# A change to a kernel

A Trainium2 kernel in raw Bass. Each change is traced through the code before it is run; then its result is given, and at the end why.

## The inputs

From the reference program:

~~~python
kernel_name = 'mk_gnn_preln_d4_gnn_r8_f17e12'
~~~

The reference program's inputs, by name, type and shape:

~~~text
x: float32 [256, 768]
src: int32 [4352]
dst: int32 [4352]
edge_type_3: int32 [4352]
edge_type_4: int32 [4352]
L0_gnn_query_embs: float32 [8, 64, 768]
L0_gnn_W_rel1: float32 [3, 768, 768]
L0_gnn_W_root1: float32 [768, 768]
L0_gnn_b1: float32 [768]
L0_gnn_W_rel2: float32 [3, 768, 768]
L0_gnn_W_root2: float32 [768, 768]
L0_gnn_b2: float32 [768]
L0_gnn_Wg: float32 [768, 1536]
L0_gnn_bg: float32 [768]
L0_gnn_Wq: float32 [768, 1536]
L0_gnn_bq: float32 [768]
L1_gnn_W1: float32 [4, 768, 768]
L1_gnn_root1: float32 [768, 768]
L1_gnn_b1: float32 [768]
L1_gnn_W2: float32 [4, 768, 768]
L1_gnn_root2: float32 [768, 768]
L1_gnn_b2: float32 [768]
L1_gnn_W3: float32 [4, 768, 768]
L1_gnn_root3: float32 [768, 768]
L1_gnn_b3: float32 [768]
L2_gnn_W1: float32 [768, 256]
L2_gnn_a_src1: float32 [4, 64]
L2_gnn_a_dst1: float32 [4, 64]
L2_gnn_b1: float32 [256]
L2_gnn_W2: float32 [256, 256]
L2_gnn_a_src2: float32 [1, 256]
L2_gnn_a_dst2: float32 [1, 256]
L2_gnn_b2: float32 [256]
L2_gnn_Wm1: float32 [256, 256]
L2_gnn_bm1: float32 [256]
L2_gnn_Wm2: float32 [256, 768]
L2_gnn_bm2: float32 [768]
L3_gnn_W1: float32 [768, 768]
L3_gnn_a_src1: float32 [8, 96]
L3_gnn_a_dst1: float32 [8, 96]
L3_gnn_b1: float32 [768]
L3_gnn_W2: float32 [768, 768]
L3_gnn_a_src2: float32 [1, 768]
L3_gnn_a_dst2: float32 [1, 768]
L3_gnn_b2: float32 [768]
~~~

## The kernel

This version passes the check below. Parts that the changes do not touch are left out, as marked.

~~~python
from contextlib import ExitStack
import concourse.bass as bass
from concourse import mybir
P = 128
N = 256
NT = N // P
F = 768
KC = F // P
FH = F // 2
E = 4352
EC = E // P
B, L = 8, 64
NB = N // B
LH = L // 2
R3, R4 = 3, 4
PACK = 4608.0
MID = 2048.0
ROUND = 1.5 * 2.0 ** 23
ZU = 2
FOLDED = [s % 5 in (1, 3) for s in range(KC * B)]
STEPS = KC * B
NU = 33
NEG = -1.0e30
EPS = 1e-5
SLOPE = 0.2
F32, F32R, BF16 = mybir.dt.float32, mybir.dt.float32r, mybir.dt.bfloat16
I32, I16 = mybir.dt.int32, mybir.dt.int16
ALU, ACT, AX = mybir.AluOpType, mybir.ActivationFunctionType, mybir.AxisListType
C_IOTA, C_P, C_P64, C_P32 = 0, N, N + 1, N + 2
C_ALL = N + 3
SLOTS = 8
PSLOTS = 3
SELK = 8
BIAS_ROWS = 4
GAT = [(4, 64, 0, 256, 0), (1, 256, 512, 768, 256), (8, 96, 1024, 1792, 768), (1, 768, 2560, 3328, 1536)]
GB_M1, GB_M2 = 512, 2304
PROJ = [(6, 256, 0, 30), (2, 256, 1536, 30), (2, 256, 2048, 30), (2, 768, 2560, 30), (6, 768, 0, 31), (6, 768, 0, 32)]
PTILE = [0, 3, 4, 5, 6, 9, 12]
class Chain:
    def __init__(self, eng, sem):
        self.eng, self.sem, self.n = eng, sem, 0
    def step(self, ins):
        self.n += 1
        ins.then_inc(self.sem, 1)
        self.eng.wait_ge(self.sem, self.n)
def build(nc, x, ei, qT, consts, brows, gbias, gavec, W, out):
    ctx = ExitStack()
    with ctx:
        at = [nc.sbuf_base]
        def place(size):
            o = (at[0] + 31) // 32 * 32
            at[0] = o + size
            return o
        def sb(name, shape, dt, off=None):
            size = 1
            for s in shape[1:]:
                size *= s
            size *= {F32: 4, F32R: 4, I32: 4, BF16: 2, I16: 2}[dt]
            o = place(size) if off is None else off
            return nc.alloc_sbuf_tensor_at(name, shape, dt, offset=o)
        def sem(name):
            return ctx.enter_context(nc.semaphore(name))
        ps = ctx.enter_context(nc.psum_tensor("ps", [P, 8, 512], F32))
# ... lines 64 to 69 left out
        H = sb("h", [P, NT, F], F32)
        t_off = place(6144)
        qiT = sb("qi_t", [P, KC, N], F32, t_off)
        A3 = sb("a3", [P, NT, R3, N], F32R)
        A4i = sb("a4_i", [P, NT, R4, N], I16)
# ... lines 75 to 77 left out
        X = sb("x", [P, NT, F], F32)
        ident = sb("ident", [P, P], F32)
# ... lines 80 to 84 left out
        Bias = sb("bias", [P, 2 * F], F32R)
# ... lines 86 to 88 left out
        HG = sb("hg", [P, B // 2, F], F32R, z_off)
        QG = sb("qg", [P, B, F], F32R, z_off + 4 * F * B // 2)
# ... lines 91 to 99 left out
        OH = sb("onehot_src", [P, SLOTS, N], BF16, g_off)
        V = sb("onehot_dst", [P, SLOTS, 3 * N], BF16, g_off + 2 * SLOTS * N)
# ... lines 102 to 106 left out
        Hh = sb("h_hi", [P, NT, F], F32R, g_off)
        Hl = sb("h_lo", [P, NT, F], F32R, g_off + 6144)
        PR = sb("prod", [P, PSLOTS, 2048], F32, g_off)
        alpha = sb("alpha", [P, NT, F], F32, g_off + 12288)
        tq = sb("tanh_q", [P, NT, F], F32, g_off + 18432)
        A4 = sb("a4", [P, NT, R4, N], F32R, z_off)
        hau = sb("h_aug", [P, 1568], F32, z_off)
        MR = sb("max_rows", [64, N], F32R, z_off + 6400)
        av = sb("a_vec", [P, 4096], F32, z_off + 8192)
        cnt = sb("count", [P, 2, NT, N], F32, z_off + 24576)
# ... lines 117 to 119 left out
        AR = sb("logit_rows", [64, 2, N], F32R, z_off + 34816)
# ... lines 121 to 129 left out
        s_chain = sem("s_chain")
# ... lines 131 to 133 left out
        s_H, s_hhi, s_h = sem("s_H"), sem("s_hhi"), sem("s_h")
# ... lines 135 to 137 left out
        s_fold, s_brow, s_off, s_rv, s_a4t, s_a4 = (
            sem(n) for n in ("s_fold", "s_brow", "s_off", "s_rv", "s_a4t", "s_a4"))
# ... lines 140 to 142 left out
        s_gate1, s_gate2 = sem("s_gate1"), sem("s_gate2")
        s_z, s_sig, s_mul, s_add, s_red = sem("s_z"), sem("s_sig"), sem("s_mul"), sem("s_add"), sem("s_red")
        s_qihi, s_qilo, s_tr, s_tanh, s_alpha = (sem(n) for n in ("s_qihi", "s_qilo", "s_tr", "s_tanh", "s_alpha"))
        s_x2, s_res, s_gv = sem("s_x2"), sem("s_res"), sem("s_gv")
        s_cntT, s_cnt = sem("s_cntT"), sem("s_cnt")
# ... lines 148 to 153 left out
        def nodes(ap):
            return ap.rearrange("(t p) f -> p t f", p=P)
        def two_banks(nt):
            return ps[:, 2 * nt:2 * nt + 2, 0:FH]
        def halves(ap):
            return ap.rearrange("p (h f) -> p h f", h=2)
        def tile3(j):
            return ps[:, 4 + j, :].rearrange("p (k n) -> p k n", k=2)
        def head_views(g):
            hn, c = GAT[g][:2]
            w = hn * N
            hv = hau[:, 0:NT * hn * (c + 1)].rearrange("p (t h c) -> p t h c", t=NT, h=hn)
            return hn, c, w, (w + 511) // 512, hv
        def logit_banks(g, t):
            wide = GAT[g][0] * N > 1024
            return (4, 0) if wide else (4 + 2 * t, 2 * t)
        def wait_out(eng, group, t, U):
            if t == 0:
                eng.wait_ge(s_out, group + 1)
            else:
                eng.wait_ge(s_used, 3 * U + 3)
        @block.sync
        def _(sp):
            def load_slab(U, j):
                sp.dma_start(Wr[:, j, :], W[U, :, j, :] if isinstance(U, int)
                             else W[bass.DynSlice(U, 1), :, j, :].rearrange("o p f -> p (o f)")).then_inc(s_raw[j], 16)
            sp.dma_start(const_in[:], consts).then_inc(s_const, 16)
            sp.dma_start(bias_in[:], brows).then_inc(s_bias, 16)
# ... lines 182 to 192 left out
        def _(pool):
            ch = Chain(pool, s_pchain)
            def w_lo(U):
                for j in range(3):
                    w_lo_slab(U, j)
            def w_lo_slab(U, j):
                pool.wait_ge(s_whi, 3 * U + (j + 1))
                pool.tensor_tensor(Wl[:, j, :], Wr[:, j, :], Wh[:, j, :], ALU.subtract).then_inc(s_wlo, 1)
            def rstd(n):
                pool.wait_ge(s_var, n + 1)
                pool.tensor_tensor(small[:, 48:50], small[:, 44:46], mhalf[:], ALU.pow).then_inc(s_rstd, 1)
# ... lines 204 to 207 left out
            def equal(out_, count, rest_, col):
                return pool.tensor_scalar(out_, count.broadcast_to(rest_), const_in[:, col:col + 1], None, ALU.is_equal)
# ... lines 210 to 212 left out
            equal(selb[:], num[:, 0:SELK].unsqueeze(2), [P, SELK, P], C_P32)
            pool.tensor_scalar(ident[:], num, const_in[:, C_P:C_P + 1], None, ALU.is_equal).then_inc(s_cst, 1)
            w_lo(0)
            rstd(0)
            for b in range(2):
                equal(SELn[:, b, :].rearrange("p (n l) -> p n l", l=LH), num[:, b * NB:(b + 1) * NB].unsqueeze(2),
                      [P, NB, LH], C_P64)
            for h in range(2):
                ins = equal(SELl[:, h, :].rearrange("p (n l) -> p n l", l=LH),
                            num[:, h * LH:(h + 1) * LH].unsqueeze(1), [P, NB // 2, LH], C_P64)
            ins.then_inc(s_cst, 1)
            w_lo(1)
            with pool.Fori(0, 2) as i:
                for v in range(1, 6):
                    w_lo(7 * i + (1 + v))
                for f in range(KC):
                    for b in range(B):
                        st = f * B + b
                        if f in (1, 2, 3) and b == 2:
                            w_lo_slab(7 * i + 7, f - 1)
                        if f in (3, 5) and b == 5:
                            w_lo_slab(7 * i + 8, (f - 3) // 2)
                        pool.wait_ge(s_mul, ZU * (STEPS * i + (st + 1)))
                        sums = PR[:, st % PSLOTS, 0:1024]
                        ins = pool.tensor_tensor(sums, sums, PR[:, st % PSLOTS, 1024:2048], ALU.add)
                        if FOLDED[st]:
                            ins.then_inc(s_fold, 1)
                            pool.wait_ge(s_fold, sum(FOLDED) * i + sum(FOLDED[:st + 1]))
                            s3 = sums.rearrange("p (n l) -> p n l", l=LH)
                            ins = pool.tensor_tensor(s3[:, :, 0:LH // 2], s3[:, :, 0:LH // 2], s3[:, :, LH // 2:LH], ALU.add)
                        ins.then_inc(s_add, 1)
                w_lo_slab(7 * i + 8, 2)
            rstd(1)
# ... lines 246 to 249 left out
            def attention(g):
# ... lines 251 to 259 left out
                z3 = zb[:, 0, 0:w].rearrange("p (h n) -> p h n", h=hn)
                pool.tensor_tensor(z3, z3, cnt[:, loop, 0, :].unsqueeze(1).broadcast_to([P, hn, N]),
                                   ALU.mult).then_inc(g_p0, 1)
            pool.wait_ge(s_gv, 32)
# ... lines 264 to 273 left out
        def _(act):
            ch = Chain(act, s_achain)
            def copy(o, i):
                return act.activation(o, i, ACT.Copy)
            def w_hi_slab(U, j, first=False):
                act.wait_ge(s_raw[j], 16 * U + 16)
                if not first:
                    act.wait_ge(s_used, 3 * U + (j - 2))
                copy(Wh[:, j, :], Wr[:, j, :]).then_inc(s_whi, 1)
            def w_hi_piece(U, j, n):
                if n == 0:
                    act.wait_ge(s_raw[j], 16 * U + 16)
                    act.wait_ge(s_used, 3 * U + (j - 2))
                c = slice(n * F, (n + 1) * F)
                ins = copy(Wh[:, j, c], Wr[:, j, c])
                if n == 1:
                    ins.then_inc(s_whi, 1)
            def w_hi(U, first=False):
                for j in range(3):
                    w_hi_slab(U, j, first)
            def yt_hi(T, slot, scaled=None):
                for j in range(3):
                    if scaled is None:
                        act.wait_ge(s_yt, T + (j + 1))
                    else:
                        act.wait_ge(s_scale, scaled + (j + 1))
                    copy(YTh[:, slot, 2 * j:2 * j + 2, :], tile3(j)).then_inc(s_ythi, 1)
            def relu_norm(n, h_sem):
                act.wait_ge(s_norm, 2 * n + 2)
                for t in range(NT):
                    act.activation(H[:, t, :], H[:, t, :], ACT.Relu).then_inc(h_sem, 1)
            def h_hi(n):
                act.wait_ge(s_H, n)
                for t in range(NT):
                    copy(Hh[:, t, :], H[:, t, :]).then_inc(s_hhi, 1)
# ... lines 309 to 312 left out
            for t in range(2):
                copy(YTh[:, t, :, :], qTf[:, :, t * N:(t + 1) * N]).then_inc(s_qhi, 1)
            w_hi(0, first=True)
            relu_norm(0, s_H)
            for t in range(2):
                for u in range(NT):
                    if t == 0:
                        act.wait_ge(s_out, u + 1)
                    else:
                        wait_out(act, 2, u, 0)
                    for g in range(2):
                        copy(halves(QG[0:64, 4 * t + 2 * u + g, :]), ps[64 * g:64 * g + 64, 2 * u:2 * u + 2, 0:FH]
                             ).then_inc(s_qghi, 1)
                if t == 0:
                    act.wait_ge(s_acount, 1)
                    copy(A4t[:], A4i[:]).then_inc(s_a4t, 1)
                    h_hi(2)
                    w_hi_slab(1, 0)
            for j in (1, 2):
                w_hi_slab(1, j)
            with act.Fori(0, 2) as i:
                yt_hi(15 * i, 0)
                for v in range(4):
                    if v < 3:
                        yt_hi(None, (v + 1) % 2, 9 * i + 3 * v)
                    w_hi(7 * i + (2 + v))
                for t in range(NT):
                    wait_out(act, 3 * i + 3, t, 7 * i + 4)
                    act.activation(halves(H[:, t, :]), two_banks(t), ACT.Relu).then_inc(s_H, 1)
                yt_hi(15 * i + 12, 0)
                w_hi(7 * i + 6)
                def hg_hi(pair):
                    if pair % 2 == 0:
                        wait_out(act, 3 * i + 4, pair // 2, 7 * i + 5)
                    r = 64 * (pair % 2)
                    copy(halves(HG[0:64, pair, :]), ps[r:r + 64, 2 * (pair // 2):2 * (pair // 2) + 2, 0:FH]
                         ).then_inc(s_hghi, 1)
                hg_hi(0)
                hg_hi(1)
                for f in range(KC):
                    for b in range(B):
                        st = f * B + b
                        if st in (1, 3):
                            hg_hi(2 + st // 2)
                        for k in range(2 * ZU):
                            act.wait_ge(s_z, 2 * ZU * STEPS * i + (2 * ZU * st + k + 1))
                            act.activation(ps[:, 4 + k, :], ps[:, 4 + k, :], ACT.Sigmoid).then_inc(s_sig, 1)
                        if f in (1, 2, 3) and b < 2:
                            w_hi_piece(7 * i + 7, f - 1, b)
                        if f in (3, 5) and b in (3, 4):
                            w_hi_piece(7 * i + 8, (f - 3) // 2, b - 3)
                        if f > 0 and b == 2:
                            act.wait_ge(s_red, STEPS * i + B * f)
                            copy(YTh[:, 1, f - 1, :], qiT[:, f - 1, :]).then_inc(s_qihi, 1)
                act.wait_ge(s_red, STEPS * i + STEPS)
                copy(YTh[:, 1, KC - 1, :], qiT[:, KC - 1, :]).then_inc(s_qihi, 1)
                act.wait_ge(s_tr, i + 1)
                tflat = ps[:, 4:7, :].rearrange("p b n -> p (b n)")
                for t in range(NT):
                    act.activation(tq[:, t, :], tflat[:, t * F:(t + 1) * F], ACT.Tanh).then_inc(s_tanh, 1)
                for t in range(NT):
                    wait_out(act, 3 * i + 5, t, 7 * i + 7)
                    act.activation(halves(alpha[:, t, :]), two_banks(t), ACT.Sigmoid).then_inc(s_alpha, 1)
                w_hi_slab(7 * i + 8, 2)
                h_hi(4 * i + 6)
            act.wait_ge(s_h, 6)
            act.dma_start(av[:], gavec.partition_broadcast(P)).then_inc(s_gv, 16)
            act.dma_start(gb[:], gbias.partition_broadcast(P)).then_inc(s_gv, 16)
            copy(A4[:], A4i[:]).then_inc(s_a4, 1)
            relu_norm(1, s_H)
            h_hi(12)
            with act.Fori(0, 2) as i:
                yt_hi(15 * i + 30, 0)
                for v in range(5):
                    if v < 4:
                        yt_hi(None, (v + 1) % 2, 12 * i + (18 + 3 * v))
                    w_hi(5 * i + (16 + v))
                for t in range(NT):
                    wait_out(act, i + 9, t, 5 * i + 19)
                    act.activation(halves(H[:, t, :]), two_banks(t), ACT.Relu).then_inc(s_H, 1)
                h_hi(2 * i + 14)
            yt_hi(60, 0)
            for v in range(5):
                if v < 4:
                    yt_hi(None, (v + 1) % 2, 42 + 3 * v)
                w_hi(26 + v)
            relu_norm(2, p_H)
            def proj_hi(q):
                for j in range(PTILE[q + 1] - PTILE[q]):
                    act.wait_ge(p_t, PTILE[q] + j + 1)
                    copy(YTh[:, 0, 2 * j:2 * j + 2, :], tile3(j)).then_inc(p_hi, 1)
            def gat(g, q):
                hn, c, _, _, _ = GAT[g]
                hv = hau[:, 0:NT * hn * (c + 1)].rearrange("p (t h c) -> p t h c", t=NT, h=hn)
                for t in range(NT):
                    act.wait_ge(p_out, 2 * q + t + 1)
                    if hn * c == F:
                        src = two_banks(t)
                        if hn == 1:
                            dst = halves(hv[:, t, 0, 0:c])
                            copy(dst, src).then_inc(g_h, 1)
                        else:
                            for u in range(2):
                                ins = copy(hv[:, t, 4 * u:4 * u + 4, 0:c],
                                           ps[:, 2 * t + u, 0:FH].rearrange("p (h c) -> p h c", c=c))
                            ins.then_inc(g_h, 1)
                    else:
                        copy(hv[:, t, :, 0:c], ps[:, 2 * t, 0:hn * c].rearrange("p (h c) -> p h c", c=c)).then_inc(g_h, 1)
                w, nb = hn * N, (hn * N + 511) // 512
# ... lines 422 to 435 left out
            act.wait_ge(p_out, 8)
            w_hi(31, first=True)
            relu_norm(3, p_H)
            proj_hi(4)
            gat(2, 4)
            w_hi(32, first=True)
            act.wait_ge(g_el, 2)
            act.activation(elu_t[:], elu_t[:], ACT.Exp).then_inc(g_ex2, 1)
# ... lines 444 to 446 left out
        def _(pe):
            def parts(slot, k, t, Wk, cols=((0, 0, FH), (1, FH, FH))):
                out_ = []
                for Y, Wx in ((YTh, Wh), (YTh, Wl), (YTl, Wh)):
                    for bank, c0, w in cols:
                        out_.append((ps[:, 2 * t + bank, 0:w], Y[:, slot, k, t * P:(t + 1) * P], Wk(Wx, c0, w)))
                return out_
            def slab_chunk(k):
                return lambda Wx, c0, w: Wx[:, k // 2, (k % 2) * F + c0:(k % 2) * F + c0 + w]
            def bias_mm(row, slot):
                for t in range(NT):
                    for h in range(2):
                        if isinstance(slot, int):
                            rhs = Bias[:, slot * F + h * FH:slot * F + (h + 1) * FH]
                        else:
                            rhs = Bias[:, bass.DynSlice(slot * F + h * FH, FH)]
                        pe.matmul(ps[:, 2 * t + h, 0:FH], selb[:, row, :], rhs, start=True, stop=False)
            def product(U, slot, ready, bias, release=True, fresh=False):
                if bias is not None:
                    bias_mm(*bias)
                def chunks(j, t, end):
                    for k in (2 * j, 2 * j + 1):
                        for n, (o, a, b_) in enumerate(parts(slot, k, t, slab_chunk(k))):
                            mm = pe.matmul(o, a, b_, start=(fresh and k == 0 and n < 2),
                                           stop=(end and k == KC - 1 and n >= 4))
                    return mm
                for j in range(3):
                    pe.wait_ge(s_wlo, 3 * U + (j + 1))
                    if ready is not None:
                        pe.wait_ge(s_ytlo, ready + (j + 1))
                    for t in range(NT):
                        mm = chunks(j, t, last_unit[0])
                        if last_unit[0] and j == 2 and (t == 0 or not release):
                            mm.then_inc(s_out, 1)
                    if release:
                        mm.then_inc(s_used, 1)
            last_unit = [False]
            def transposed(src, sem_, src_ready, count, chunks=KC):
                for t in range(NT):
                    pe.wait_ge(src_ready, count - (1 - t))
                    for j in range(chunks // 2):
                        for kk in range(2):
                            k = 2 * j + kk
                            ins = pe.transpose(ps[:, 4 + j, kk * N + t * P:kk * N + (t + 1) * P],
                                               src[:, t, k * P:(k + 1) * P], ident[:])
                        if t == NT - 1:
                            ins.then_inc(sem_, 1)
            def aggregate(A, r, prev):
                for j in range(3):
                    pe.wait_ge(s_ytlo, prev + (j + 1))
                    for kk in range(2):
                        k = 2 * j + kk
                        n = 0
                        for t in range(NT):
                            for Hx in (Hh, Hl):
                                ins = pe.matmul(ps[:, 4 + j, kk * N:(kk + 1) * N], Hx[:, t, k * P:(k + 1) * P],
                                                A[:, t, r, :], start=(n == 0), stop=(n == 3))
                                n += 1
                    ins.then_inc(s_yt, 1)
            def count_chunk(slot, last, ready):
                pe.wait_ge(s_oh, ready)
                for t in range(NT):
                    for u in range(2):
                        ins = pe.matmul(ps[:, 4 + 2 * t + u, 0:FH], OH[:, slot, t * P:(t + 1) * P],
                                        V[:, slot, u * FH:(u + 1) * FH], start=False, stop=last)
                ins.then_inc(s_adj, 1)
# ... lines 513 to 515 left out
            def count_group(i):
                for u in range(SLOTS):
                    count_chunk(u, False, SLOTS * i + (u + 1))
# ... lines 519 to 522 left out
            pe.wait_ge(s_qlo, 1)
            product(0, 0, None, (3, 1), release=False)
            with pe.Fori(2, EC // SLOTS) as i:
                count_group(i)
# ... lines 527 to 529 left out
            pe.wait_ge(s_qglo, 4)
            product(0, 1, None, (3, 1))
            last_unit[0] = False
            pe.wait_ge(s_acount, 1)
            for r, bank, c in ((0, 4, 0), (1, 4, N), (2, 5, 0)):
                for t in range(NT):
                    ins = pe.matmul(ps[:, bank, c:c + N], ones[:], A3[:, t, r, :], start=(t == 0), stop=(t == 1))
            pe.wait_ge(s_a4t, 1)
            for r in range(R4):
                for t in range(NT):
                    ins = pe.matmul(ps[:, 6 + r // 2, (r % 2) * N:(r % 2 + 1) * N], ones[:], A4t[:, t, r, :],
                                    start=(t == 0), stop=(t == 1))
            ins.then_inc(s_deg, 1)
            pe.wait_ge(s_rinv, 1)
            pe.wait_ge(s_cst, 2)
            with pe.Fori(0, 2) as i:
                T = 15 * i
                U = 7 * i + 1
                transposed(H, s_yt, s_H, 4 * i + 2)
                pe.wait_ge(s_h, 2 * i + 2)
                aggregate(A3, 0, T)
                pe.wait_ge(s_qglo, 8)
                for v in range(4):
                    last_unit[0] = v == 3
                    product(U + v, v % 2, T + 3 * v, (0, i) if v == 0 else None)
                    if v < 2:
                        aggregate(A3, v + 1, T + 3 * (v + 1))
                transposed(H, s_yt, s_H, 4 * i + 4)
                last_unit[0] = True
                product(U + 4, 0, T + 12, None, fresh=True)
                last_unit[0] = False
                def gate_arguments(f, b, u):
                    k = ZU * (f * B + b) + u
                    if k >= ZU:
                        pe.wait_ge(s_mul, ZU * STEPS * i + (k - 1))
                    for h in range(2):
                        pe.matmul(ps[:, 4 + 2 * u + h, :], HG[:, b // 2, f * P:(f + 1) * P],
                                  SELn[:, b % 2, h * 512:(h + 1) * 512], start=True, stop=False)
                    for h in range(2):
                        pe.matmul(ps[:, 4 + 2 * u + h, :], QG[:, b, f * P:(f + 1) * P], SELl[:, u, :],
                                  start=False, stop=True).then_inc(s_z, 1)
                for f in range(KC):
                    hq = [m for kk in range(2) for t in range(NT) for m in parts(0, 2 * f + kk, t, slab_chunk(2 * f + kk))] \
                        if f < 3 else []
                    qq = [m for t in range(NT) for m in parts(1, f - 1, t, slab_chunk(f - 1))] if f > 0 else []
                    for b in range(B):
                        st = f * B + b
                        if f == 0:
                            pe.wait_ge(s_hglo, 4 * i + (b // 2 + 1))
                        gate_arguments(f, b, 0)
                        if f < 3 and (f > 0 or b >= 4):
                            if b == (4 if f == 0 else 0):
                                pe.wait_ge(s_wlo, 3 * (U + 5) + (f + 1))
                            if (f, b) == (0, 4):
                                pe.wait_ge(s_hglo, 4 * i + 4)
                                bias_mm(1, i)
                            for o, a, b_ in hq[3 * b:3 * b + 3] if f > 0 else hq[6 * (b - 4):6 * (b - 4) + 6]:
                                mm = pe.matmul(o, a, b_, start=False, stop=False)
                            if b == B - 1:
                                mm.then_inc(s_used, 1)
                        if f > 0 and b >= 4:
                            if b == 4:
                                pe.wait_ge(s_wlo, 3 * (U + 6) + ((f - 1) // 2 + 1))
                                pe.wait_ge(s_qilo, 6 * i + f)
                            for o, a, b_ in qq[3 * (b - 4):3 * (b - 4) + 3]:
                                mm = pe.matmul(o, a, b_, start=False, stop=False)
                            if b == B - 1 and f in (2, 4):
                                mm.then_inc(s_used, 1)
                        gate_arguments(f, b, 1)
                pe.wait_ge(s_mul, ZU * STEPS * i + ZU * STEPS)
                pe.wait_ge(s_red, STEPS * i + STEPS)
                tflat = ps[:, 4:7, :].rearrange("p b n -> p (b n)")
                for t in range(NT):
                    for f in range(KC):
                        ins = pe.transpose(tflat[:, t * F + f * P:t * F + (f + 1) * P],
                                           qiT[:, f, t * P:(t + 1) * P], ident[:])
                ins.then_inc(s_tr, 1)
                pe.wait_ge(s_wlo, 3 * (U + 6) + 3)
                pe.wait_ge(s_qilo, 6 * i + 6)
                for t in range(NT):
                    for n, (o, a, b_) in enumerate(parts(1, KC - 1, t, slab_chunk(KC - 1))):
                        mm = pe.matmul(o, a, b_, start=False, stop=(n >= 4))
                    mm.then_inc(s_out if t == 0 else s_used, 1)
            def layer1(i, last):
                T = 15 * i + 30
                U = 5 * i + 15
                transposed(H, s_yt, s_H, 2 * i + 12)
                if last:
                    pe.wait_ge(s_cnt, 1)
                    for t in range(NT):
                        for u in range(NT):
                            ins = pe.transpose(ps[:, 7, t * N + u * P:t * N + (u + 1) * P],
                                               cnt[:, 1, u, t * P:(t + 1) * P], ident[:])
                    ins.then_inc(s_cntT, 1)
                else:
                    pe.wait_ge(s_a4, 1)
                pe.wait_ge(s_h, 2 * i + 8)
                aggregate(A4, 0, T)
                for v in range(5):
                    last_unit[0] = v == 4
                    product(U + v, v % 2, T + 3 * v, ((3, 0) if last else (2, i)) if v == 0 else None)
                    if v < 3:
                        aggregate(A4, v + 1, T + 3 * (v + 1))
                last_unit[0] = False
            with pe.Fori(0, 2) as i:
                layer1(i, False)
            layer1(2, True)
            def project(q):
                chunks, w, off, unit = PROJ[q]
                if q > 0:
                    pe.wait_ge(p_lo, PTILE[q])
                transposed(H, p_t, p_H, 2 * q + 2, chunks)
                cols = ((0, 0, w),) if w <= 512 else ((0, 0, FH), (1, FH, FH))
                pe.wait_ge(s_wlo, 3 * unit + 3)
                for k in range(chunks):
                    if k % 2 == 0:
                        pe.wait_ge(p_lo, PTILE[q] + k // 2 + 1)
                    for t in range(NT):
                        ms = parts(0, k, t, lambda Wx, c0, n: Wx[:].rearrange("p j f -> p (j f)")[:, off + k * w + c0:off + k * w + c0 + n], cols)
                        for n, (o, a, b_) in enumerate(ms):
                            mm = pe.matmul(o, a, b_, start=(k == 0 and n < len(cols)),
                                           stop=(k == chunks - 1 and n >= 2 * len(cols)))
                        if k == chunks - 1:
                            mm.then_inc(p_out, 1)
# ... lines 654 to 657 left out
                def bank_of(base, h):
                    return ps[:, base + h // 2, (h % 2) * N:(h % 2 + 1) * N]
# ... lines 660 to 722 left out
        def _(dve):
            ch = Chain(dve, s_chain)
            TT = dve.tensor_tensor
            def norm_stats(src):
                for t in range(NT):
                    for h in range(2):
                        ins = dve.bn_stats(small[:, 12 * t + 6 * h:12 * t + 6 * h + 6], src[:, t, h * FH:(h + 1) * FH])
                ch.step(ins)
                for t in range(NT):
                    ins = dve.bn_aggr(small[:, 24 + 2 * t:26 + 2 * t],
                                      small[:, 12 * t:12 * t + 12])
                ch.step(ins)
                mv = small[:, 24:28].rearrange("p (t s) -> p t s", t=NT)
                dve.tensor_scalar(small[:, 44:46], mv[:, :, 1], EPS, None, ALU.add).then_inc(s_var, 1)
            def norm_apply(src, n):
                dve.wait_ge(s_rstd, n + 1)
                for t in range(NT):
                    dve.tensor_scalar(H[:, t, :], src[:, t, :], small[:, 24 + 2 * t:25 + 2 * t], small[:, 48 + t:49 + t],
                                      ALU.subtract, ALU.mult).then_inc(s_norm, 1)
            def h_lo(n):
                for t in range(NT):
                    dve.wait_ge(s_hhi, n + (t + 1))
                    TT(Hl[:, t, :], H[:, t, :], Hh[:, t, :], ALU.subtract).then_inc(s_h, 1)
            def yt_lo_tile(T, slot, j):
                dve.wait_ge(s_ythi, T + (j + 1))
                TT(YTl[:, slot, 2 * j:2 * j + 2, :], tile3(j), YTh[:, slot, 2 * j:2 * j + 2, :],
                   ALU.subtract).then_inc(s_ytlo, 1)
            def yt_root(T):
                for j in range(3):
                    yt_lo_tile(T, 0, j)
            def yt_relation(T, slot, deg, r, nth):
                dve.reciprocal(rinv[:], deg[:, r, :]).then_inc(s_rv, 1)
                dve.wait_ge(s_rv, nth)
                for j in range(4):
                    if j < 3:
                        dve.wait_ge(s_yt, T + (j + 1))
                        TT(tile3(j), tile3(j), rinv[:].unsqueeze(1).broadcast_to([P, 2, N]),
                           ALU.mult).then_inc(s_scale, 1)
                    if j > 0:
                        yt_lo_tile(T, slot, j - 1)
# ... lines 763 to 769 left out
            for k, col, t0 in ((2, 2, 0), (3, 3, 0), (4, 3, 2)):
                ch.step(dve.tensor_scalar(tmp, edge_i[:, col, :], float(t0 + 1), PACK, ALU.is_equal, ALU.mult))
                ch.step(dve.scalar_tensor_tensor(out=ef(k), in0=edge_i[:, col, :], scalar=float(t0), in1=tmp,
                                                 op0=ALU.is_equal, op1=ALU.add))
            def onehots(c, slot, wait):
                if wait is not None:
                    dve.wait_ge(s_adj, wait)
                col = lambda k: (edge_f[:, k, c:c + 1] if isinstance(c, int) else edge_f[:, k, bass.DynSlice(c, 1)])
                dve.tensor_scalar(OH[:, slot, :], iota[:], col(0), None, ALU.is_equal)
                for k in range(3):
                    ins = dve.tensor_scalar(V[:, slot, k * N:(k + 1) * N], iota[:], col(1), col(2 + k),
                                            ALU.is_equal, ALU.mult)
                ins.then_inc(s_oh, 1)
# ... lines 783 to 797 left out
            def qg_lo(t):
                for k in range(4 * t, 4 * t + 4):
                    u, g = k % 4 // 2, k % 2
                    dve.wait_ge(s_qghi, k + 1)
                    TT(halves(QG[64:128, k, :]), ps[64 * g:64 * g + 64, 2 * u:2 * u + 2, 0:FH], halves(QG[0:64, k, :]),
                       ALU.subtract).then_inc(s_qglo, 1)
# ... lines 804 to 812 left out
            ch.step(dve.tensor_scalar(other[:], other[:], ROUND, -ROUND, ALU.add, ALU.add))
            dve.tensor_scalar(A3[:, :, 1, :], other[:, :, 0:N], MID, None, ALU.add)
            for k in range(2):
                dve.tensor_scalar(A4i[:, :, 2 * k + 1, :], other[:, :, (k + 1) * N:(k + 2) * N], MID, None, ALU.add)
            for t in range(NT):
                for k in range(3):
                    lo = k * N
                    while lo < (k + 1) * N:
                        hi = min((k + 1) * N, (lo // FH + 1) * FH)
                        dst = A3[:, t, 0, lo - k * N:hi - k * N] if k == 0 else A4i[:, t, 2 * (k - 1), lo - k * N:hi - k * N]
                        ins = dve.scalar_tensor_tensor(out=dst, in0=other[:, t, lo:hi], scalar=-PACK,
                                                       in1=ps[:, 4 + 2 * t + lo // FH, lo % FH:lo % FH + hi - lo],
                                                       op0=ALU.mult, op1=ALU.add)
                        lo = hi
            ch.step(ins)
            ch.step(TT(rest[:], A4i[:, :, 0, :], A4i[:, :, 1, :], ALU.add))
            for a_, op in ((A4i[:, :, 2, :], ALU.add), (A4i[:, :, 3, :], ALU.add), (A3[:, :, 0, :], ALU.subtract)):
                ch.step(TT(rest[:], rest[:], a_, op))
            TT(A3[:, :, 2, :], rest[:], A3[:, :, 1, :], ALU.subtract).then_inc(s_acount, 1)
            h_lo(0)
            dve.wait_ge(s_deg, 1)
            ch.step(dve.tensor_scalar(deg3[:, 0:2, :], ps[:, 4, :].rearrange("p (r n) -> p r n", r=2), 1.0, None, ALU.max))
            ch.step(dve.tensor_scalar(deg3[:, 2, :], ps[:, 5, 0:N], 1.0, None, ALU.max))
            dve.tensor_scalar(deg4[:].rearrange("p (b r) n -> p b (r n)", b=2), ps[:, 6:8, :], 1.0, None,
                              ALU.max).then_inc(s_rinv, 1)
            dve.wait_ge(s_rinv, 1)
            qg_lo(1)
            with dve.Fori(0, 2) as i:
                T = 15 * i
                yt_root(T)
                for v in range(1, 4):
                    yt_relation(T + 3 * v, v % 2, deg3, v - 1, R3 * i + v)
                yt_root(T + 12)
                def hg_lo(pair):
                    dve.wait_ge(s_hghi, 4 * i + (pair + 1))
                    r = 64 * (pair % 2)
                    TT(halves(HG[64:128, pair, :]), ps[r:r + 64, 2 * (pair // 2):2 * (pair // 2) + 2, 0:FH],
                       halves(HG[0:64, pair, :]), ALU.subtract).then_inc(s_hglo, 1)
                hg_lo(0)
                hg_lo(1)
                def reduce(st):
                    f, b = st // B, st % B
                    dve.wait_ge(s_add, STEPS * i + (st + 1))
                    dve.tensor_reduce(qiT[:, f, b * NB:(b + 1) * NB], PR[:, st % PSLOTS, 0:1024].rearrange(
                        "p (n l) -> p n l", l=LH)[:, :, 0:LH // 2 if FOLDED[st] else LH],
                                      AX.X, ALU.add).then_inc(s_red, 1)
                def qi_lo(f):
                    dve.wait_ge(s_qihi, 6 * i + (f + 1))
                    TT(YTl[:, 1, f, :], qiT[:, f, :], YTh[:, 1, f, :], ALU.subtract).then_inc(s_qilo, 1)
                for st in range(STEPS):
                    f, b = st // B, st % B
                    if st in (1, 3):
                        hg_lo(2 + st // 2)
                    if st >= PSLOTS:
                        dve.wait_ge(s_red, STEPS * i + (st - PSLOTS + 1))
                    for u in range(ZU):
                        if u == 1 and st >= 2:
                            reduce(st - 2)
                        dve.wait_ge(s_sig, 2 * (ZU * STEPS * i + (ZU * st + u + 1)))
                        l0 = b * L + u * LH
                        TT(PR[:, st % PSLOTS, u * 1024:(u + 1) * 1024].rearrange("p (n l) -> p n l", l=LH),
                           ps[:, 4 + 2 * u:6 + 2 * u, :].rearrange("p b (n l) -> p (b n) l", l=LH),
                           qTf[:, f, l0:l0 + LH].unsqueeze(1).broadcast_to([P, NB, LH]), ALU.mult).then_inc(s_mul, 1)
                    if f > 0 and b == 3:
                        qi_lo(f - 1)
                reduce(STEPS - 2)
                reduce(STEPS - 1)
                qi_lo(KC - 1)
                for t in range(NT):
                    dve.wait_ge(s_tanh, 2 * i + (t + 1))
                    TT(tq[:, t, :], tq[:, t, :], H[:, t, :], ALU.subtract).then_inc(s_gate1, 1)
                for t in range(NT):
                    dve.wait_ge(s_gate1, 2 * i + (t + 1))
                    dve.wait_ge(s_alpha, 2 * i + (t + 1))
                    TT(tq[:, t, :], tq[:, t, :], alpha[:, t, :], ALU.mult).then_inc(s_gate2, 1)
                for t in range(NT):
                    dve.wait_ge(s_gate2, 2 * i + (t + 1))
                    TT(H[:, t, :], H[:, t, :], tq[:, t, :], ALU.add).then_inc(s_H, 1)
                h_lo(2 * i + 2)
            ch.step(TT(X[:], X[:], H[:], ALU.add))
            norm_stats(X)
            norm_apply(X, 1)
            h_lo(6)
            def layer1(i):
                T = 15 * i + 30
                yt_root(T)
                for v in range(1, 5):
                    if not isinstance(i, int) or v != 2:
                        pass
                    else:
                        attention_counts()
                    yt_relation(T + 3 * v, v % 2, deg4, v - 1, 2 * R3 + (R4 * i + v))
            def attention_counts():
                dve.wait_ge(s_cntT, 1)
                cT = ps[:, 7, :].rearrange("p (t n) -> p t n", t=NT)
                dve.tensor_scalar(noedge_d[:, 1, :, :], cT, 0.0, NEG, ALU.is_equal, ALU.mult)
                dve.tensor_scalar(noedge_s[:, 1, :, :], cnt[:, 1, :, :], 0.0, -NEG, ALU.is_equal, ALU.mult)
                dve.tensor_scalar(noedge_s[:, 0, :, :], cnt[:, 0, :, :], 0.0, -NEG, ALU.is_equal, ALU.mult)
                dve.tensor_copy(identb[:], ident[:])
                dve.tensor_scalar(AR[:], ident[0:64, 0:1].unsqueeze(2).broadcast_to([64, 2, N]), 0.0, None, ALU.mult)
                ch.step(dve.tensor_copy(looped[:], cT))
                for t in range(NT):
                    ins = TT(looped[:, t, t * P:(t + 1) * P], looped[:, t, t * P:(t + 1) * P], ident[:], ALU.add)
                ch.step(ins)
                ch.step(dve.tensor_scalar(noedge_d[:, 0, :, :], looped[:], 0.0, NEG, ALU.is_equal, ALU.mult))
            with dve.Fori(0, 2) as i:
                layer1(i)
                h_lo(2 * i + 8)
            ch.step(TT(cnt[:, 1, :, :], A4i[:, :, 0, :], A4i[:, :, 1, :], ALU.add))
            ch.step(TT(cnt[:, 1, :, :], cnt[:, 1, :, :], A4i[:, :, 2, :], ALU.add))
            ch.step(TT(cnt[:, 1, :, :], cnt[:, 1, :, :], A4i[:, :, 3, :], ALU.add))
            ch.step(dve.tensor_copy(cnt[:, 0, :, :], cnt[:, 1, :, :]))
            for t in range(NT):
                ins = TT(cnt[:, 0, t, t * P:(t + 1) * P], cnt[:, 0, t, t * P:(t + 1) * P], ident[:], ALU.add)
            ins.then_inc(s_cnt, 1)
            layer1(2)
            for t in range(NT):
                wait_out(dve, 11, t, 29)
                TT(halves(X[:, t, :]), halves(X[:, t, :]), two_banks(t), ALU.add).then_inc(s_res, 1)
            dve.wait_ge(s_res, 2)
            norm_stats(X)
            norm_apply(X, 2)
            dve.wait_ge(s_gv, 32)
            def proj_lo(q):
                for j in range(PTILE[q + 1] - PTILE[q]):
                    dve.wait_ge(p_hi, PTILE[q] + j + 1)
                    TT(YTl[:, 0, 2 * j:2 * j + 2, :], tile3(j), YTh[:, 0, 2 * j:2 * j + 2, :],
                       ALU.subtract).then_inc(p_lo, 1)
            def rows_hi_lo(rows, src, hn, done):
                ch.step(dve.tensor_copy(rows[0:hn], src))
                TT(rows[32:32 + hn], src, rows[0:hn], ALU.subtract).then_inc(done, 1)
            def gat(g, last=False):
                hn, c, w, nb, hv = head_views(g)
                o_s, o_b = GAT[g][2], GAT[g][4]
# ... lines 947 to 955 left out
                dve.tensor_reduce(small[:, 80:80 + NT * hn], zb[:, 0, 0:NT * hc].rearrange("p (h c) -> p h c", c=c),
                                  AX.X, ALU.add).then_inc(g_al, 1)
                dve.wait_ge(g_alT, g + 1)
                rows_hi_lo(AR, ps[0:hn, 4, :].rearrange("p (k n) -> p k n", k=2), hn, g_ar)
# ... lines 960 to 982 left out
                z3 = zb[:, 1, 0:w].rearrange("p (h n) -> p h n", h=hn)
                TT(z3, z3, cnt[:, g // 2, 1, :].unsqueeze(1).broadcast_to([P, hn, N]), ALU.mult).then_inc(g_p1, 1)
                for t in range(NT):
                    dve.wait_ge(g_o, 2 * g + t + 1)
# ... lines 987 to 1002 left out
            def relu_to_h(hc):
                for t in range(NT):
                    dve.tensor_scalar(H[:, t, 0:hc], gout[:, t, 0:hc], 0.0, None, ALU.max).then_inc(p_H, 1)
# ... lines 1006 to 1041 left out
def kernel(**inputs):
# ... lines 1043 to 1046 left out
    def unit(w):
        return w.reshape(KC, P, F).transpose(1, 0, 2).reshape(P, 3, 2 * F)
# ... lines 1049 to 1083 left out
    args = [nc.dram_tensor(n, v.shape, mybir.dt.from_np(v.dtype), kind="ExternalInput").ap() for n, v in arrays.items()]
    result = nc.dram_tensor("result", (N, F), F32, kind="ExternalOutput").ap()
# ... lines 1086 to 1089 left out
~~~

## The check

Each version is built for the chip and then run in the instruction-level simulator with its race detector on. The run must end, and the outputs must be finite and agree with the reference within bounds. A version can fail by a data race, a semaphore race, a deadlock, NaN or inf, wrong values, a read of memory that it has not written, or a refusal by the build. The simulator fills memory that was never written with NaN and refuses most reads of bytes that still belong to an earlier tile. The race detector takes semaphore waits and drains, with what follows from them, as order. Queue order serves between TensorE's matmuls and transposes, except in the row-tile case below; on another engine it does not order a compute instruction's write after an earlier compute instruction's read, whatever the distance. It also counts as data races, when nothing orders them, two engines on one PSUM bank and 32-partition quadrant, reads included; two matmuls from different row tiles of one tiling mode into one bank and quadrant; and two Pool instructions in which different Q7 cores both read or both write the same 16 partitions, the cores being counted from each operand's start partition. A wait on an engine's compute instruction covers its earlier compute instructions. Most reads of SBUF or PSUM bytes last written under another tensor's name are refused, padding included.

## Change 1, to the kernel above

~~~diff
--- before.py
+++ after.py
@@ -232,6 +232,8 @@
                             w_lo_slab(7 * i + 7, f - 1)
                         if f in (3, 5) and b == 5:
                             w_lo_slab(7 * i + 8, (f - 3) // 2)
+                        if st == STEPS - 1:
+                            continue
                         pool.wait_ge(s_mul, ZU * (STEPS * i + (st + 1)))
                         sums = PR[:, st % PSLOTS, 0:1024]
                         ins = pool.tensor_tensor(sums, sums, PR[:, st % PSLOTS, 1024:2048], ALU.add)
@@ -326,12 +328,12 @@
                 if t == 0:
                     act.wait_ge(s_acount, 1)
                     copy(A4t[:], A4i[:]).then_inc(s_a4t, 1)
-                    h_hi(2)
                     w_hi_slab(1, 0)
             for j in (1, 2):
                 w_hi_slab(1, j)
             with act.Fori(0, 2) as i:
                 yt_hi(15 * i, 0)
+                h_hi(4 * i + 2)
                 for v in range(4):
                     if v < 3:
                         yt_hi(None, (v + 1) % 2, 9 * i + 3 * v)
@@ -374,15 +376,14 @@
                     wait_out(act, 3 * i + 5, t, 7 * i + 7)
                     act.activation(halves(alpha[:, t, :]), two_banks(t), ACT.Sigmoid).then_inc(s_alpha, 1)
                 w_hi_slab(7 * i + 8, 2)
-                h_hi(4 * i + 6)
-            act.wait_ge(s_h, 6)
+            act.wait_ge(s_gate2, 4)
             act.dma_start(av[:], gavec.partition_broadcast(P)).then_inc(s_gv, 16)
             act.dma_start(gb[:], gbias.partition_broadcast(P)).then_inc(s_gv, 16)
             copy(A4[:], A4i[:]).then_inc(s_a4, 1)
             relu_norm(1, s_H)
-            h_hi(12)
             with act.Fori(0, 2) as i:
                 yt_hi(15 * i + 30, 0)
+                h_hi(2 * i + 12)
                 for v in range(5):
                     if v < 4:
                         yt_hi(None, (v + 1) % 2, 12 * i + (18 + 3 * v))
@@ -390,8 +391,8 @@
                 for t in range(NT):
                     wait_out(act, i + 9, t, 5 * i + 19)
                     act.activation(halves(H[:, t, :]), two_banks(t), ACT.Relu).then_inc(s_H, 1)
-                h_hi(2 * i + 14)
             yt_hi(60, 0)
+            h_hi(16)
             for v in range(5):
                 if v < 4:
                     yt_hi(None, (v + 1) % 2, 42 + 3 * v)
@@ -461,7 +462,7 @@
                         else:
                             rhs = Bias[:, bass.DynSlice(slot * F + h * FH, FH)]
                         pe.matmul(ps[:, 2 * t + h, 0:FH], selb[:, row, :], rhs, start=True, stop=False)
-            def product(U, slot, ready, bias, release=True, fresh=False):
+            def product(U, slot, ready, bias, release=True, fresh=False, between=None):
                 if bias is not None:
                     bias_mm(*bias)
                 def chunks(j, t, end):
@@ -471,6 +472,8 @@
                                            stop=(end and k == KC - 1 and n >= 4))
                     return mm
                 for j in range(3):
+                    if between is not None and j == 2:
+                        between()
                     pe.wait_ge(s_wlo, 3 * U + (j + 1))
                     if ready is not None:
                         pe.wait_ge(s_ytlo, ready + (j + 1))
@@ -546,12 +549,13 @@
                 T = 15 * i
                 U = 7 * i + 1
                 transposed(H, s_yt, s_H, 4 * i + 2)
-                pe.wait_ge(s_h, 2 * i + 2)
-                aggregate(A3, 0, T)
+                def first_sums():
+                    pe.wait_ge(s_h, 2 * i + 2)
+                    aggregate(A3, 0, T)
                 pe.wait_ge(s_qglo, 8)
                 for v in range(4):
                     last_unit[0] = v == 3
-                    product(U + v, v % 2, T + 3 * v, (0, i) if v == 0 else None)
+                    product(U + v, v % 2, T + 3 * v, (0, i) if v == 0 else None, between=first_sums if v == 0 else None)
                     if v < 2:
                         aggregate(A3, v + 1, T + 3 * (v + 1))
                 transposed(H, s_yt, s_H, 4 * i + 4)
@@ -565,7 +569,6 @@
                     for h in range(2):
                         pe.matmul(ps[:, 4 + 2 * u + h, :], HG[:, b // 2, f * P:(f + 1) * P],
                                   SELn[:, b % 2, h * 512:(h + 1) * 512], start=True, stop=False)
-                    for h in range(2):
                         pe.matmul(ps[:, 4 + 2 * u + h, :], QG[:, b, f * P:(f + 1) * P], SELl[:, u, :],
                                   start=False, stop=True).then_inc(s_z, 1)
                 for f in range(KC):
@@ -614,22 +617,24 @@
                 T = 15 * i + 30
                 U = 5 * i + 15
                 transposed(H, s_yt, s_H, 2 * i + 12)
-                if last:
-                    pe.wait_ge(s_cnt, 1)
-                    for t in range(NT):
-                        for u in range(NT):
-                            ins = pe.transpose(ps[:, 7, t * N + u * P:t * N + (u + 1) * P],
-                                               cnt[:, 1, u, t * P:(t + 1) * P], ident[:])
-                    ins.then_inc(s_cntT, 1)
-                else:
-                    pe.wait_ge(s_a4, 1)
-                pe.wait_ge(s_h, 2 * i + 8)
-                aggregate(A4, 0, T)
+                def first_sums():
+                    if not last:
+                        pe.wait_ge(s_a4, 1)
+                    pe.wait_ge(s_h, 2 * i + 6)
+                    aggregate(A4, 0, T)
                 for v in range(5):
                     last_unit[0] = v == 4
-                    product(U + v, v % 2, T + 3 * v, ((3, 0) if last else (2, i)) if v == 0 else None)
+                    product(U + v, v % 2, T + 3 * v, ((3, 0) if last else (2, i)) if v == 0 else None,
+                            between=first_sums if v == 0 else None)
                     if v < 3:
                         aggregate(A4, v + 1, T + 3 * (v + 1))
+                    if last and v == 1:
+                        pe.wait_ge(s_cnt, 1)
+                        for t in range(NT):
+                            for u in range(NT):
+                                ins = pe.transpose(ps[:, 7, t * N + u * P:t * N + (u + 1) * P],
+                                                   cnt[:, 1, u, t * P:(t + 1) * P], ident[:])
+                        ins.then_inc(s_cntT, 1)
                 last_unit[0] = False
             with pe.Fori(0, 2) as i:
                 layer1(i, False)
@@ -829,7 +834,6 @@
             for a_, op in ((A4i[:, :, 2, :], ALU.add), (A4i[:, :, 3, :], ALU.add), (A3[:, :, 0, :], ALU.subtract)):
                 ch.step(TT(rest[:], rest[:], a_, op))
             TT(A3[:, :, 2, :], rest[:], A3[:, :, 1, :], ALU.subtract).then_inc(s_acount, 1)
-            h_lo(0)
             dve.wait_ge(s_deg, 1)
             ch.step(dve.tensor_scalar(deg3[:, 0:2, :], ps[:, 4, :].rearrange("p (r n) -> p r n", r=2), 1.0, None, ALU.max))
             ch.step(dve.tensor_scalar(deg3[:, 2, :], ps[:, 5, 0:N], 1.0, None, ALU.max))
@@ -840,6 +844,7 @@
             with dve.Fori(0, 2) as i:
                 T = 15 * i
                 yt_root(T)
+                h_lo(2 * i)
                 for v in range(1, 4):
                     yt_relation(T + 3 * v, v % 2, deg3, v - 1, R3 * i + v)
                 yt_root(T + 12)
@@ -852,7 +857,7 @@
                 hg_lo(1)
                 def reduce(st):
                     f, b = st // B, st % B
-                    dve.wait_ge(s_add, STEPS * i + (st + 1))
+                    dve.wait_ge(s_add, (STEPS - 1) * i + (st + 1))
                     dve.tensor_reduce(qiT[:, f, b * NB:(b + 1) * NB], PR[:, st % PSLOTS, 0:1024].rearrange(
                         "p (n l) -> p n l", l=LH)[:, :, 0:LH // 2 if FOLDED[st] else LH],
                                       AX.X, ALU.add).then_inc(s_red, 1)
@@ -876,7 +881,9 @@
                     if f > 0 and b == 3:
                         qi_lo(f - 1)
                 reduce(STEPS - 2)
-                reduce(STEPS - 1)
+                dve.wait_ge(s_mul, ZU * STEPS * (i + 1))
+                dve.tensor_reduce(qiT[:, KC - 1, (B - 1) * NB:B * NB], PR[:, (STEPS - 1) % PSLOTS, :].rearrange(
+                    "p (u n l) -> p n u l", u=ZU, l=LH), AX.XY, ALU.add).then_inc(s_red, 1)
                 qi_lo(KC - 1)
                 for t in range(NT):
                     dve.wait_ge(s_tanh, 2 * i + (t + 1))
@@ -888,20 +895,28 @@
                 for t in range(NT):
                     dve.wait_ge(s_gate2, 2 * i + (t + 1))
                     TT(H[:, t, :], H[:, t, :], tq[:, t, :], ALU.add).then_inc(s_H, 1)
-                h_lo(2 * i + 2)
             ch.step(TT(X[:], X[:], H[:], ALU.add))
             norm_stats(X)
             norm_apply(X, 1)
-            h_lo(6)
             def layer1(i):
                 T = 15 * i + 30
                 yt_root(T)
+                h_lo(2 * i + 4)
                 for v in range(1, 5):
-                    if not isinstance(i, int) or v != 2:
-                        pass
-                    else:
+                    if isinstance(i, int) and v == 2:
+                        counts_of_all()
+                    if isinstance(i, int) and v == 4:
                         attention_counts()
                     yt_relation(T + 3 * v, v % 2, deg4, v - 1, 2 * R3 + (R4 * i + v))
+            def counts_of_all():
+                ch.step(TT(cnt[:, 1, :, :], A4i[:, :, 0, :], A4i[:, :, 1, :], ALU.add))
+                ch.step(TT(cnt[:, 1, :, :], cnt[:, 1, :, :], A4i[:, :, 2, :], ALU.add))
+                ch.step(TT(cnt[:, 1, :, :], cnt[:, 1, :, :], A4i[:, :, 3, :], ALU.add))
+                ch.step(dve.tensor_copy(cnt[:, 0, :, :], cnt[:, 1, :, :]))
+                for t in range(NT):
+                    ins = TT(cnt[:, 0, t, t * P:(t + 1) * P], cnt[:, 0, t, t * P:(t + 1) * P], ident[:], ALU.add)
+                ins.then_inc(s_cnt, 1)
+                dve.wait_ge(s_cnt, 1)
             def attention_counts():
                 dve.wait_ge(s_cntT, 1)
                 cT = ps[:, 7, :].rearrange("p (t n) -> p t n", t=NT)
@@ -917,14 +932,6 @@
                 ch.step(dve.tensor_scalar(noedge_d[:, 0, :, :], looped[:], 0.0, NEG, ALU.is_equal, ALU.mult))
             with dve.Fori(0, 2) as i:
                 layer1(i)
-                h_lo(2 * i + 8)
-            ch.step(TT(cnt[:, 1, :, :], A4i[:, :, 0, :], A4i[:, :, 1, :], ALU.add))
-            ch.step(TT(cnt[:, 1, :, :], cnt[:, 1, :, :], A4i[:, :, 2, :], ALU.add))
-            ch.step(TT(cnt[:, 1, :, :], cnt[:, 1, :, :], A4i[:, :, 3, :], ALU.add))
-            ch.step(dve.tensor_copy(cnt[:, 0, :, :], cnt[:, 1, :, :]))
-            for t in range(NT):
-                ins = TT(cnt[:, 0, t, t * P:(t + 1) * P], cnt[:, 0, t, t * P:(t + 1) * P], ident[:], ALU.add)
-            ins.then_inc(s_cnt, 1)
             layer1(2)
             for t in range(NT):
                 wait_out(dve, 11, t, 29)
~~~

### Trace

1. The hunks, in order.
 - Pool: at `st == STEPS - 1` the PR add is skipped (s_mul wait, s_add).
 - ACT: `h_hi(2)`, `h_hi(4 * i + 6)`, `h_hi(12)`, `h_hi(2 * i + 14)` become `h_hi(4 * i + 2)`, `h_hi(2 * i + 12)`, `h_hi(16)`, each after a `yt_hi` (Hh, s_hhi).
 - ACT: the wait `s_h, 6` before the av/gb DMAs becomes `s_gate2, 4`.
 - PE: `product` gets `between`, run before j == 2. The first aggregate (banks 4-6) goes there in both layer loops.
 - PE: the two h loops of `gate_arguments` merge (s_z).
 - PE `layer1`: the s_h target becomes 2i+6, and the cnt transposes (bank 7, s_cntT) move to after v == 1.
 - DVE: `h_lo(0)`, `h_lo(2 * i + 2)`, `h_lo(6)`, `h_lo(2 * i + 8)` go; `h_lo(2 * i)` and `h_lo(2 * i + 4)` come after `yt_root`.
 - DVE: the s_add target uses STEPS-1, and the last step becomes one AX.XY reduce over PR slot 2.
 - DVE: the count sums move into `counts_of_all` at v == 2, and `attention_counts` to v == 4.

2. Pool's skip. STEPS = 48, last st = 47, and 47 % 5 = 2, so FOLDED[47] is False and s_fold totals stay. s_add rises by 47 per trip. The DVE waits `(STEPS - 1) * i + (st + 1)`: i = 0 st 0 wants 1, st 46 wants 47; i = 1 st 0 wants 48, st 46 wants 94. All match. At f = 5, b = 7 no `w_lo_slab` falls under the `continue`, because those stand at b 2 and 5 and above it.

3. The last reduce. `dve.wait_ge(s_mul, ZU * STEPS * (i + 1))` wants 96 then 192, exactly what the two multiplies per step have given after st 47, so the DVE's own writes to slot 2 are complete before the read. "(u n l) -> p n u l" gives [128, 32, 2, 32]; XY sums u and l, leaving 32 values for `qiT[:, 5, 224:256]`. That is the former sum in another order. s_red still reaches 48 per trip, which PE and ACT want. Does tq or alpha overwrite slot 2 too early? ACT writes tq after s_tr, which follows PE's `s_red` wait; closed.

4. Merged gate loop. s_z increments still come in the order h = 0, 1, and ACT index k = 2u+h reads bank 4+k. PE's start of bank 4+2u+1 while ACT works on bank 4+2u is another bank. Both are behind the same s_mul wait. Nothing changes.

5. s_hhi and s_h counts. ACT now makes five pairs: trips 0 and 1 of the first loop, trips 0 and 1 of the second, and one after it. The DVE calls `h_lo` with 0, 2, 4, 6, 8, waiting for s_hhi up to 10. PE waits s_h for 2, 4, then 6, 8, 10. s_H targets: 2 after `relu_norm(0)`; 4 and 6 in trip 0; 8 and 10 in trip 1; 12 after `relu_norm(1)`; 14 and 16. `h_hi` asks 2, 6, 12, 14, 16. The counts agree.

6. Can `between` stall? PE i = 0: transposes give s_yt 1..3; ACT copies the tiles and then Hh; DVE makes YTl (s_ytlo 1..3) and then Hl. PE's products at j = 0, 1 need s_ytlo 2 and unit 1's weights, whose ACT copies precede the loop. `first_sums` needs s_h 2, which hangs on ACT and DVE steps that need no later PE work. In `layer1` it also needs s_a4, given before that loop. The aggregates overwrite banks 4-6 after `s_ytlo, prev + (j + 1)`, hence after the ACT and DVE reads. No cycle appears.

7. YT slots. After aggregate 0 ACT writes YTh slot 1 while PE finishes j = 2 from slot 0; these are different bytes. Slot 0 is rewritten only after aggregate 1, which follows product 0. Closed.

8. Hh and Hl bytes. Hh is g_off..+6144, Hl +6144..+12288; PR slots take 8192 each. For trip 1, ACT writes Hh after its earlier `s_red` waits and after s_yt; the DVE writes Hl after s_hhi, so behind those same waits. alpha and tq start at +12288. The one-hot tables of the start are done with before s_acount, which ACT has waited on. H is overwritten by ACT's Relu only after s_out, which is after PE's s_h wait and so after both reads of H.

9. The removed `h_lo(2 * i + 2)` at the end of the DVE loop carried a wait. Before, `dve.wait_ge(s_hhi, n + (t + 1))` stood between the H writes and what follows: ACT's `h_hi(4 * i + 6)` waited for s_H, that is for both DVE adds, and the DVE then waited for s_hhi. Does anything replace it? After the change the sequence at the end of trip 1 is
 - `dve.wait_ge(s_gate2, 2 * i + (t + 1))`,
 - `TT(H[:, t, :], H[:, t, :], tq[:, t, :], ALU.add).then_inc(s_H, 1)` for t = 0, 1,
 - `ch.step(TT(X[:], X[:], H[:], ALU.add))`.
The add into H for t = 1 is the DVE's last datapath instruction before the X add, which reads `H[:]`, t = 1 included. The s_gate2 waits concern tq, not the H write. No DVE wait on s_H, s_hhi or s_chain stands between; `ch.step` waits only after its instruction.

10. Does DVE queue order cover this? The Trainium skill, page "VectorE: DVE Perf Modes", says the drain does not make a same-engine read-after-write safe: with no semaphore between consecutive ops, the reader saw the writer's tail stale. It names one intervening DVE op as a remedy, yet none follows the t = 1 add. The loop's branch is a sequencer instruction there, not a DVE op. The printed code guards such pairs throughout: s_gate1 and s_gate2 between the gate steps, s_res before `norm_stats(X)`, Chain or another semaphore such as s_rv elsewhere. `dve.Fori` shows no drain in the printed lines. The question closes as a fault: write of H, then read of H, unordered.

11. The other end waits. ACT's `s_gate2, 4` before av and A4 at z_off: s_gate2 follows s_alpha, which follows PE's last s_out, so HG and QG reads through PE are done. `norm_apply(X, 1)` writes H after the X add's chain wait. That place holds.

12. Counts. `counts_of_all` runs at v == 2 on the DVE; each step is chained and s_cnt is waited. PE waits s_cnt after aggregate(A4, 2), which needed the s_ytlo of v = 2, issued after the counts. Then come s_cntT and the DVE at v == 4. Bank 7 is outside banks 4-6 of the aggregates and 0-3 of the products. The aliases of noedge, looped and identb are partly left out; no guess is made.

13. Weighing. Counts, waits and shapes of the moved work agree. The one open pair is the X add reading H[:, 1, :] directly behind the DVE's own write, after the removal of the h_lo whose s_hhi wait had ordered them. It lies in straight-line code that every run reaches, before any later fault could matter. The forecast is a data race on H in SBUF; the remaining doubt is whether the loop's exit carries a drain that is not printed.

Verdict before the run: it fails with a data race (chance of passing: 12 in 100).

### Result

The version failed with a data race.

~~~text
RaceCondition: Single-core race (core 0)
READ(h_54) without proper synchronization with prior op WRITE(h_54) which is DVE instruction #565, but this READ is only synchronized with DVE instructions through #564.
Prior Instruction I-7352 : DVE TensorTensor wait:S[s_gate2]>=R[DVE_tmp_6298] out=[dt.float32@h_54_set:[[1536, 128], [1, 768]]] in=[dt.float32@h_54_set:[[1536, 128], [1, 768]], dt.float32@tanh_q_90_set:[[1536, 128], [1, 768]]] op=AluOpType.add  update:S[s_H]++1
Current Instruction I-7357 : DVE TensorTensor out=[dt.float32@x_61_set:[[1536, 128], [1, 1536]]] in=[dt.float32@x_61_set:[[1536, 128], [1, 1536]], dt.float32@h_54_set:[[1536, 128], [1, 1536]]] op=AluOpType.add  update:S[s_chain]++1
~~~

## Trying a fix

Step 9 found it: DVE instruction #565, updating s_H, is the t = 1 add into H; the s_chain instruction, ordered only through #564, is the X add. A wait on s_H must cover 2 + 2 * 4 = 10 increments.

~~~diff
--- before.py
+++ after.py
@@ -896,4 +896,5 @@
                     dve.wait_ge(s_gate2, 2 * i + (t + 1))
                     TT(H[:, t, :], H[:, t, :], tq[:, t, :], ALU.add).then_inc(s_H, 1)
+            dve.wait_ge(s_H, 10)
             ch.step(TT(X[:], X[:], H[:], ALU.add))
             norm_stats(X)
~~~

The tenth s_H increment belongs to the t = 1 add of trip 1, so the wait orders both H writes before the X read. The next increments come from relu_norm(1), which needs s_norm and therefore this add, so the count is exact and no cycle arises. The moved h_lo calls still wait for s_hhi. What remains is a fault hidden behind the first, likely in left-out aliases of the count tables. Chance of passing: 86 in 100.

The patched version passed the check.

The run confirms that ordering the adds into H before the X add closes the race; the patched version was not run on a chip. "is the t = 1 add" is not in the message, which names no t: if #564 is the second `s_gate2` multiply, the last write waited for, #565 is the t = 0 add. A wait for 10 covers both. The patch cures the fault and takes back no line of the change.

## Why change 1 failed

Queue order on the Vector engine orders no read after a write; the check wants a wait or drain, and the Trainium skill denies that the engine's own flush makes it safe. Before, the `s_hhi` wait in `h_lo(2 * i + 2)` stood between the adds into H and the X add; the change moved that call away.

Chip harm is unclear, not run: the skill's measured stale reads include a freshly written tail, while this reader reaches the t = 1 columns only after 768 others.

The trace in hindsight. Steps 9 and 10 decided it, with the right lost wait. Step 13's "one open pair" is too narrow for the checker: the t = 0 add had no wait before the X add either. Two offsets are false. Step 8, "alpha and tq start at +12288": `alpha` does, `tq` starts at g_off + 18432. Step 11, "av and A4 at z_off": `A4` starts at z_off, `av` at z_off + 8192. Neither touches the verdict. The recounts of s_add (47 per trip), s_H (2 to 16), s_hhi and s_h (10) hold. The doubt left in step 13, whether the loop's exit carries a drain, is settled for the checker: nothing there supplies the order. Step 12 left the aliases of `noedge`, `looped` and `identb` open; the patched version passes with them unchanged.

To carry over. When a helper call that moves elsewhere contained a semaphore wait, check whether each later access to bytes that earlier instructions used, with a write on either side, still follows a wait or drain that covers them. This holds between compute instructions on one queue too: outside TensorE the check does not take queue order alone between them.
